# A change to a kernel

A Trainium2 kernel in raw Bass. Each change is traced through the code before it is run; then its result is given, and at the end why.

## The inputs

From the reference program:

~~~python
kernel_name = 'mk_seq_postln_d1_jaxref_r4_444ed0'
_drawn_inputs = setup_inputs
def setup_inputs(seed: int=0):
    np.random.seed(seed)
    _w = jnp.asarray
    def _L0_attn_setup():
        import jax, jax.numpy as jnp
        import numpy as np
        STAGES = 3
        CAUSAL = True
        def sine_positional_encoding(T, D, dtype=jnp.float32):
            pos = jnp.arange(T, dtype=dtype)[:, None]
            i = jnp.arange(D)[None, :]
            angle = pos / jnp.power(jnp.asarray(10000.0, dtype), (2 * (i // 2)).astype(dtype) / D)
            return jnp.where(i % 2 == 0, jnp.sin(angle), jnp.cos(angle))
        key = jax.random.key(seed)
        kX, kWp, kbp, kWf, kbf = jax.random.split(key, 5)
        B, T, D = (4, 1024, 256)
        X = jax.random.normal(kX, (B, T, D), dtype=jnp.float32)
        Wp = jax.random.normal(kWp, (D, (STAGES + 1) * D), dtype=jnp.float32) / np.sqrt(D)
        bp = jnp.zeros(((STAGES + 1) * D,), dtype=jnp.float32)
        Wf = jax.random.normal(kWf, (D, STAGES * D), dtype=jnp.float32) / np.sqrt(D)
        bf = jnp.zeros((STAGES * D,), dtype=jnp.float32)
        return {'X': X, 'Wp': Wp, 'bp': bp, 'Wf': Wf, 'bf': bf}
    _L0_attn_in = _L0_attn_setup()
    def _L0_ffn_setup():
        import jax, jax.numpy as jnp
        import numpy as np
        DIM = 256
        HIDDEN = 768
        SCALE = 1.0 / 127.0
        def _dequant(w_int, dtype):
            return w_int.astype(dtype) * jnp.asarray(SCALE, dtype)
        key = jax.random.key(seed)
        k_x, k_g, k_u, k_d = jax.random.split(key, 4)
        x = jax.random.normal(k_x, (4, 512, DIM), dtype=jnp.float32)
        w_gate = jax.random.randint(k_g, (HIDDEN, DIM), -127, 128, dtype=jnp.int32)
        w_up = jax.random.randint(k_u, (HIDDEN, DIM), -127, 128, dtype=jnp.int32)
        w_down = jax.random.randint(k_d, (DIM, HIDDEN), -127, 128, dtype=jnp.int32)
        return {'x': x, 'w_gate': w_gate, 'w_up': w_up, 'w_down': w_down}
    _L0_ffn_in = _L0_ffn_setup()
    _d = {'L0_attn_X': _L0_attn_in['X'], 'L0_attn_Wp': _L0_attn_in['Wp'], 'L0_attn_bp': _L0_attn_in['bp'], 'L0_attn_Wf': _L0_attn_in['Wf'], 'L0_attn_bf': _L0_attn_in['bf'], 'L0_ffn_w_gate': _L0_ffn_in['w_gate'], 'L0_ffn_w_up': _L0_ffn_in['w_up'], 'L0_ffn_w_down': _L0_ffn_in['w_down']}
    _x0 = _d['L0_attn_X']
    _d['L0_attn_X'] = jax.random.normal(jax.random.fold_in(jax.random.key(seed), 1), (4, 2048, 256), dtype=_x0.dtype)
    del _x0
    return _d
def setup_inputs(seed=0):
    import zlib
    import numpy as np
    out = dict(_drawn_inputs(seed))
    spreads = {'L0_attn_bp': (0.0, 0.1), 'L0_attn_bf': (0.0, 0.1)}
    factors = {}
    for name, (base, spread) in spreads.items():
        noise = np.random.default_rng([zlib.crc32(name.encode()), seed]).standard_normal(out[name].shape)
        drawn = base * np.exp(spread * noise) if base else spread * noise
        out[name] = jnp.asarray(drawn.astype(out[name].dtype))
    for name, factor in factors.items():
        out[name] = (out[name] * factor).astype(out[name].dtype)
    return out
~~~

## The kernel

This version passes the check below. Parts that the changes do not touch are left out, as marked.

~~~python
from contextlib import ExitStack
import numpy as np
import concourse.bass as bass
from concourse import mybir
F32 = mybir.dt.float32
F16 = mybir.dt.float16
I32 = mybir.dt.int32
ALU = mybir.AluOpType
ACT = mybir.ActivationFunctionType
AX_X = mybir.AxisListType.X
P = 128
SEG = (4, 8, 12, 15, 16)
LAG = 2
NB, T, D = 4, 2048, 256
NS = 3
NA = T // P
NG, CG = 4, 64
NSUB, CS = 4, 16
W = NB * CG
SW = NB * CS
PIECES = ((0, SW // 2), (SW // 2, SW)) + tuple((u * SW, (u + 1) * SW) for u in range(1, NSUB))
KT = D // P
NL = 2 * P
HID = 768
HM = HID // P
NTOK = NB * P
EPS = 1e-5
BSC = 2.0 ** -3
XS = 2.0 ** 10
HS = 2.0 ** -2
QS = 1.0 / 127.0
def program(nc, XT, X, WPG, BPG, WF, BFC, BFR, POSR, EF, EI, STEP, SEL, FLIP, ONES, IDENT, WGT, WUT, WDT, OUT):
    fscr = nc.dram_tensor("filter_rows", [NS * D, NL * 2], F16)
    y3scr = nc.dram_tensor("attn_out", [NG, P, NA * W], F32)
    fscr_ap, y3_ap = fscr.ap(), y3scr.ap()
    whole = ExitStack()
    wg = whole.enter_context(nc.sbuf_tensor("wg", [P, KT, HID], F16))
    wu = whole.enter_context(nc.sbuf_tensor("wu", [P, KT, HID], F16))
    wd = whole.enter_context(nc.sbuf_tensor("wd", [P, HM, D], F16))
    w_in = whole.enter_context(nc.semaphore("w_in"))
    w_cast = whole.enter_context(nc.semaphore("w_cast"))
    with ExitStack() as ctx:
        def sb(name, shape, dt=F32):
            return ctx.enter_context(nc.sbuf_tensor(name, shape, dt))
        def sem(name):
            return ctx.enter_context(nc.semaphore(name))
        def psum(name):
            return ctx.enter_context(nc.psum_tensor(name, [P, 512], F32))
        xp = sb("xp", [P, NA, NS + 1, W])
        yh = sb("yh", [P, NA, W], F16)
# ... lines 51 to 53 left out
        ei = sb("ei", [P, 2, T])
        step = sb("step", [P, NA - 1, P // 2], F16)
        sel = sb("sel", [P, NA, P], F16)
        flip = sb("flip", [P, P], F16)
        wf = sb("wf", [P, 2, NS * D])
        wp = sb("wp", [P, KT, NG, (NS + 1) * CG])
        bp = sb("bp", [P, NG, (NS + 1) * CG])
        bfr = sb("bfr", [P, NS * D])
        bfc = sb("bfc", [P, NS * D // P])
        xt = sb("xt", [P, 2, KT, NB, P])
        prod = sb("prod", [P, 2, 2, 2 * W])
        gz = sb("gz", [P, 3, 2, W])
        pv = sb("pv", [P, W])
        pb = sb("pb", [P, W], F16)
        junk = sb("junk", [P, 4, W], F16)
        nrm = sb("nrm", [P, len(SEG)])
        nsum = sb("nsum", [P, 1])
        ebits = sb("ebits", [P, 1], I32)
        scl = sb("scl", [P, 1], I32)
        iscl = sb("iscl", [P, 1], I32)
        ones = sb("ones", [P, P])
        spare = toep[:].rearrange("p u c l -> p (u c l)")
        posr = spare[:, 0:4 * P].bitcast(F32).rearrange("p (h l) -> p h l", h=2)
        ftmp = spare[:, 4 * P:4 * P + 2 * NS * D].bitcast(F32)
        frow = spare[:, 4 * P + 2 * NS * D:4 * P + 2 * NS * D + 6 * 2 * NL].rearrange("p (m l h) -> p m l h", m=6, h=2)
        wi = xp[:, 10:15].rearrange("p a s w -> p (a s w)").bitcast(I32)[:, 0:6 * HID].rearrange("p (q h) -> p q h", q=3)
        bank = [psum(f"bank{i}") for i in range(8)]
        b_state, b_copy, b_pre = bank[4], bank[5:7], bank[7]
        dsum = xp[:, :, 0, :].bitcast(F16).rearrange("p a (u h w) -> p a u h w", u=NSUB, h=2)
        scale = scl[:, 0:1].bitcast(F32)
        unscale = iscl[:, 0:1].bitcast(F32)
        s_const = sem("s_const")
        s_wf = sem("s_wf")
        s_tab = sem("s_tab")
        f_done = sem("f_done")
        f_zero = sem("f_zero")
        f_tmp = sem("f_tmp")
        f_hi = sem("f_hi")
        f_rows = sem("f_rows")
        f_stored = sem("f_stored")
        xt_in = [sem(f"xt_in{k}") for k in range(2)]
        toep_in = [sem(f"toep_in{k}") for k in range(NSUB)]
        proj_done = sem("proj_done")
        proj_used = sem("proj_used")
        nrm_part = sem("nrm_part")
        nrm_ready = sem("nrm_ready")
        norm_done = sem("norm_done")
        ebits_ready = sem("ebits_ready")
        scale_ready = sem("scale_ready")
# ... lines 103 to 116 left out
        gated = sem("gated")
# ... lines 118 to 120 left out
        def _(sp):
            for k in range(4):
                sp.sem_inc(y3_out[k], 16)
            sp.dma_start(wf[:], WF).then_inc(s_wf, 16)
            sp.dma_start(posr[:], POSR).then_inc(s_wf, 16)
            sp.dma_start(bfc[:], BFC).then_inc(s_wf, 16)
            for a in range(2):
                sp.dma_start(xt[:, a], XT[:, :, a]).then_inc(xt_in[a], 16)
            sp.wait_ge(f_rows, 6)
            sp.dma_start(fscr_ap.rearrange("(m p) l -> p m l", p=P),
                         frow[:].rearrange("p m l h -> p m (l h)")).then_inc(f_stored, 16)
            sp.dma_start(wi[:, 0].rearrange("p (k h) -> p k h", k=KT), WGT).then_inc(w_in, 16)
            sp.dma_start(wi[:, 1].rearrange("p (k h) -> p k h", k=KT), WUT).then_inc(w_in, 16)
            sp.dma_start(wi[:, 2].rearrange("p (k h) -> p k h", k=HM), WDT).then_inc(w_in, 16)
            sp.wait_ge(f_stored, 16)
            with sp.Fori(0, NG) as g:
                for a in range(2, NA):
                    sp.wait_ge(proj_done, g * NA + a - 1 + 1)
                    sp.dma_start(xt[:, a % 2], XT[:, :, a]).then_inc(xt_in[a % 2], 16)
                with sp.Fori(0, NS) as i:
                    n = g * NS + i
                    for u in range(NSUB):
                        sp.wait_ge(toep_done, n * NSUB + u + 1)
                        src = bass.AP(tensor=fscr_ap.tensor, offset=(i * D + g * CG + u * CS) * (2 * NL),
                                      ap=[[2, P], [2 * NL, CS], [1, 2 * P]])
                        sp.dma_start(toep[:, u], src).then_inc(toep_in[u], 16)
                for a in range(2):
                    sp.wait_ge(proj_done, g * NA + NA + 1)
                    sp.dma_start(xt[:, a], XT[:, :, a]).then_inc(xt_in[a], 16)
                for q in range(4):
                    sp.wait_ge(gated, g * NS * NA + (NS - 1) * NA + 4 * q + 4 + 1)
                    sp.dma_start(y3_ap[bass.ds(g, 1)].rearrange("o p (a w) -> p (o a) w", w=W)[:, 4 * q:4 * q + 4],
                                 xp[:, 4 * q:4 * q + 4, 0]).then_inc(y3_out[q], 16)
            for q in range(4):
                sp.wait_ge(y3_out[q], (NG + 1) * 16)
            for a in range(2):
                sp.wait_ge(xt_in[a], (NG * NA // 2 + 1) * 16)
        @block.tensor
        def _(pe):
# ... lines 160 to 163 left out
            for m in range(6):
                for h in range(2):
                    mm = pe.matmul(bank[m][:, 0:P], wf[:, h, m * P:(m + 1) * P],
                                   posr[:, h, :], start=(h == 0), stop=(h == 1))
                mm.then_inc(f_done, 1)
            pe.wait_ge(s_const, 48)
            pe.wait_ge(f_tmp, 6)
            with pe.Fori(0, NG) as g:
                for a in range(NA):
                    pair = 2 - 2 * (a % 2)
                    pe.wait_ge(proj_used, g * NA + max(a - 1, 0) + 1)
                    if a == 1:
                        pe.wait_ge(gated, g * NS * NA + 1)
                    pe.wait_ge(xt_in[a % 2], g * (NA // 2 * 16) + (a // 2 + 1) * 16)
                    for b in range(NB):
                        for k in range(KT):
                            mm = pe.matmul(bank[pair + b // 2][:, (b % 2) * W:(b % 2 + 1) * W],
                                           xt[:, a % 2, k, b, :], wp[:, k, bass.ds(g, 1), :],
                                           start=(k == 0), stop=(k == KT - 1))
                    mm.then_inc(proj_done, 1)
                with pe.Fori(0, NS) as i:
                    n = g * NS + i
                    pe.wait_ge(nrm_ready, n + 1)
                    pe.matmul(b_pre[:, 0:1], ones[:], nsum[:], start=True, stop=True).then_inc(norm_done, 1)
                    for u in range(NSUB):
# ... lines 189 to 191 left out
                        for c in range(CS):
                            if c == 0 or (u == 0 and c == CS // 2):
                                piece = u + 2 if u else c // (CS // 2) + 1
                                pe.wait_ge(yh_ready, n * len(PIECES) + piece)
                                pe.wait_ge(yl_ready, n * len(PIECES) + piece)
                            lag = toep[:, u, c, :].rearrange("p (t h) -> p h t", h=2)
                            cols = slice((u * CS + c) * NB, (u * CS + c + 1) * NB)
# ... lines 199 to 201 left out
                            mm = pe.matmul(dst, lag[:, 1], yh[:, :, cols], start=False, stop=True)
                        mm.then_inc(toep_done, 1)
                    pe.wait_ge(s_tab, 96)
                    for k in range(NA + LAG):
                        if k < NA - 1:
                            pe.wait_ge(st_copied, n * (NA - 1) + k + 1)
                            for q, (e, y) in enumerate(((0, yh), (0, yl), (2, yh))):
                                for h in range(2):
                                    mm = pe.matmul(b_state[:, h * W:(h + 1) * W], ef[:, k, e + h, :], y[:, k, :],
                                                   start=(k == 0 and q == 0 and h == 0),
                                                   stop=(k == NA - 2 and q == 2), skip_group_check=True)
                            mm.then_inc(st_done, 1)
                        if k == 0:
                            for a in range(NA - 1):
                                for y in (yh, yl):
                                    mm = pe.matmul(b_pre[0:P // 2, 0:W], step[:, a, :], y[:, a, :],
                                                   start=(a == 0 and y is yh), stop=(a == NA - 2 and y is yl))
                            mm.then_inc(pre_done, 1)
                        if k >= LAG:
                            a = k - LAG
                            dst = bank[a % 2][:, 0:W]
                            if a <= 1:
                                pe.wait_ge(toep_low, n * NSUB + NSUB)
                            else:
                                pe.wait_ge(gated, n * NA + a - 1 + 1)
                            for h in range(2):
                                mm = pe.matmul(dst, flip[:], dsum[:, a, :, h, :],
                                               start=(h == 0), stop=(h == 1 and a == 0))
                            if a >= 1:
                                if a == 1:
                                    pe.wait_ge(pb_ready, n + 1)
                                pe.matmul(dst, sel[0:P // 2, a, :], pb[0:P // 2, :], start=False, stop=False)
                                pe.wait_ge(gz_ready, n * (NA - 1) + a + 1)
                                for h in range(2):
                                    mm = pe.matmul(dst, ei[:, h, a * P:(a + 1) * P], gz[:, (a - 1) % 3, h, :],
                                                   start=False, stop=(h == 1))
                            mm.then_inc(inv_done, 1)
        @block.scalar
        def _(act):
            act.sem_inc(nrm_part, len(SEG))
            act.sem_inc(st_copied, 1)
            act.dma_start(wp[:], WPG).then_inc(s_const, 16)
            act.dma_start(bp[:], BPG.partition_broadcast(P)).then_inc(s_const, 16)
            act.dma_start(ones[:], ONES).then_inc(s_const, 16)
            act.dma_start(bfr[:], BFR.partition_broadcast(P)).then_inc(s_tab, 16)
            act.dma_start(step[:], STEP).then_inc(s_tab, 16)
            act.dma_start(sel[:], SEL).then_inc(s_tab, 16)
            act.dma_start(flip[:], FLIP).then_inc(s_tab, 16)
            act.dma_start(ef[:], EF).then_inc(s_tab, 16)
            act.dma_start(ei[:], EI).then_inc(s_tab, 16)
            for m in range(6):
                act.wait_ge(f_tmp, m + 1)
                act.wait_ge(f_zero, 1)
                nc.scalar.activation(frow[:, m, 0:P, 0], ftmp[:, m * P:(m + 1) * P], ACT.Copy).then_inc(f_hi, 1)
            act.wait_ge(w_in, 48)
            for wt, q in ((wg, 0), (wu, 1), (wd, 2)):
                nc.scalar.activation(wt[:].rearrange("p k h -> p (k h)"), wi[:, q], ACT.Copy).then_inc(w_cast, 1)
            def square(seg, before):
                act.wait_ge(nrm_part, before + len(SEG))
                first, end = (0,) + SEG, SEG
                nc.scalar.activation(junk[:, 0:end[seg] - first[seg]], xp[:, first[seg]:end[seg], 0, :], ACT.Square,
                                     accum_out=nrm[:, seg:seg + 1]).then_inc(nrm_part, 1)
            with act.Fori(0, NG) as g:
                for seg, end in enumerate(SEG):
                    act.wait_ge(proj_used, g * NA + end + 1)
                    square(seg, g * (len(SEG) * (NS + 1)) + seg)
                with act.Fori(0, NS) as i:
                    n = g * NS + i
                    squares = g * (len(SEG) * (NS + 1)) + i * len(SEG) + len(SEG)
                    act.wait_ge(scale_ready, n + 1)
                    for c0, c1 in PIECES:
                        nc.scalar.activation(yh[:, :, c0:c1], xp[:, :, 0, c0:c1], ACT.Copy,
                                             scale=scale).then_inc(yh_ready, 1)
                    for u in range(NSUB):
                        act.wait_ge(toep_done, n * NSUB + u + 1 + NSUB)
                        for h in range(2):
                            cols = slice(h * SW // 2, (h + 1) * SW // 2)
                            last = nc.scalar.activation(
                                dsum[:, :, u, 0, cols].rearrange("p a (c b) -> p c a b", b=NB),
                                bank[2 * (u % 2) + h][:, :].rearrange("p (c a b) -> p c a b", c=8, b=NB), ACT.Copy)
                        last.then_inc(toep_high, 1)
                    for k in range(NA - 1):
                        act.wait_ge(st_done, n * (NA - 1) + k + 1)
                        act.wait_ge(mult_done, n * (NA - 1) + max(k - 1, 0) + 1)
                        nc.scalar.copy(b_copy[k % 2][:, :], b_state[:, :]).then_inc(st_copied, 1)
                        if k == 1:
                            act.wait_ge(pv_ready, n + 1)
                            nc.scalar.activation(pb[0:P // 2, :], pv[0:P // 2, :], ACT.Copy).then_inc(pb_hi, 1)
                        if k in (7, 11):
                            seg = (k - 7) // 4
                            act.wait_ge(gated, n * NA + SEG[seg] + 1)
                            square(seg, squares + seg)
                    for seg in (2, 3, 4):
                        act.wait_ge(gated, n * NA + SEG[seg] + 1)
                        square(seg, squares + seg)
        @block.vector
        def _(dve):
            dve.sem_inc(gated, 1)
            dve.sem_inc(proj_used, 1)
            dve.sem_inc(mult_done, 1)
            nc.vector.memset(frow[:, :, P:NL, :], 0.0).then_inc(f_zero, 1)
            dve.wait_ge(s_wf, 48)
            for m in range(6):
                dve.wait_ge(f_done, m + 1)
                nc.vector.tensor_scalar(ftmp[:, m * P:(m + 1) * P], bank[m][:, 0:P],
                                        bfc[:, m:m + 1], None, ALU.add).then_inc(f_tmp, 1)
            for m in range(6):
                dve.wait_ge(f_hi, m + 1)
                nc.vector.tensor_tensor(frow[:, m, 0:P, 1], ftmp[:, m * P:(m + 1) * P],
                                        frow[:, m, 0:P, 0], ALU.subtract).then_inc(f_rows, 1)
            dve.wait_ge(s_const, 48)
            with dve.Fori(0, NG) as g:
                for a in range(NA):
                    if a % 4 == 0:
                        dve.wait_ge(y3_out[a // 4], g * 16 + 16)
                        dve.wait_ge(nrm_part, g * (len(SEG) * (NS + 1)) + (a // 4 + 1 if a < 12 else len(SEG)))
                    if a == 10:
                        dve.wait_ge(w_cast, 3)
                    dve.wait_ge(proj_done, g * NA + a + 1 + 1)
                    for h in range(2):
                        last = nc.vector.tensor_tensor(
                            xp[:, a].rearrange("p s (c b) -> p (s c) b", b=NB)[:, :, 2 * h:2 * h + 2],
                            bank[2 - 2 * (a % 2) + h][:, :].rearrange("p (b c) -> p c b", b=2),
                            bp[:, bass.ds(g, 1), :].rearrange("p o c -> p (o c)").unsqueeze(2).broadcast_to(
                                [P, (NS + 1) * CG, 2]), ALU.add)
                    last.then_inc(proj_used, 1)
                with dve.Fori(0, NS) as i:
                    n = g * NS + i
                    dve.wait_ge(nrm_part, g * (len(SEG) * (NS + 1)) + i * len(SEG) + 2 * len(SEG))
                    nc.vector.tensor_reduce(nsum[:], nrm[:], AX_X, ALU.add).then_inc(nrm_ready, 1)
                    dve.wait_ge(norm_done, n + 1)
                    nc.vector.tensor_scalar(ebits[:], b_pre[:, 0:1].bitcast(I32), 24, None,
                                            ALU.logical_shift_right).then_inc(ebits_ready, 1)
                    dve.wait_ge(ebits_ready, n + 1)
                    nc.vector.tensor_scalar(scl[:], ebits[:], -float(1 << 23), float(199 << 23), ALU.mult, ALU.add)
# ... lines 337 to 339 left out
                    for q, (c0, c1) in enumerate(PIECES):
                        dve.wait_ge(yh_ready, n * len(PIECES) + q + 1)
                        nc.vector.scalar_tensor_tensor(
                            out=yl[:, :, c0:c1], in0=xp[:, :, 0, c0:c1], scalar=scale,
                            in1=yh[:, :, c0:c1], op0=ALU.mult, op1=ALU.subtract).then_inc(yl_ready, 1)
                    def spread(t, rep):
                        v = t.unsqueeze(1).unsqueeze(3).broadcast_to([P, rep, CG, NB])
                        return v
# ... lines 348 to 357 left out
                    for k in range(NA + LAG):
# ... lines 359 to 367 left out
                        if k == 0:
                            dve.wait_ge(pre_done, n + 1)
                            nc.vector.scalar_tensor_tensor(
                                out=pv[0:P // 2, :].rearrange("p (c b) -> p c b", b=NB),
                                in0=b_pre[0:P // 2, 0:W].rearrange("p (c b) -> p c b", b=NB), scalar=BSC,
                                in1=bfr[0:P // 2, bass.ds(i * D + g * CG, CG)].unsqueeze(2).broadcast_to(
                                    [P // 2, CG, NB]), op0=ALU.mult, op1=ALU.mult).then_inc(pv_ready, 1)
                        if k == 1:
                            dve.wait_ge(pb_hi, n + 1)
                            nc.vector.tensor_tensor(pb[32:64, :], pv[32:64, :], pb[32:64, :],
                                                    ALU.subtract).then_inc(pb_ready, 1)
                        if k >= LAG:
                            a = k - LAG
                            dve.wait_ge(inv_done, n * NA + a + 1 + 1)
                            nc.vector.scalar_tensor_tensor(
                                out=xp[:, a, 0, :], in0=bank[a % 2][:, 0:W], scalar=unscale,
                                in1=xp[:, a, bass.ds(i + 1, 1), :].rearrange("p o w -> p (o w)"),
                                op0=ALU.mult, op1=ALU.mult).then_inc(gated, 1)
        @block.gpsimd
        def _(pool):
            pool.sem_inc(gz_ready, 1)
            with pool.Fori(0, NG) as g:
                with pool.Fori(0, NS) as i:
                    n = g * NS + i
                    for k in range(NA - 1):
                        pool.wait_ge(mult_done, n * (NA - 1) + k + 1 + 1)
                        pool.wait_ge(inv_done, n * NA + max(k - 1, 0) + 1)
                        pa, pbt = prod[:, k % 2, 0], prod[:, k % 2, 1]
                        nc.gpsimd.tensor_tensor(gz[:, k % 3, 0], pa[:, 0:W], pbt[:, W:2 * W], ALU.add)
                        nc.gpsimd.tensor_tensor(gz[:, k % 3, 1], pbt[:, 0:W], pa[:, W:2 * W],
                                                ALU.subtract).then_inc(gz_ready, 1)
    with ExitStack() as ctx:
        def sb(name, shape, dt=F32):
            return ctx.enter_context(nc.sbuf_tensor(name, shape, dt))
        def sem(name):
            return ctx.enter_context(nc.semaphore(name))
        def psum(name):
            return ctx.enter_context(nc.psum_tensor(name, [P, 512], F32))
        ident = sb("ident", [P, P])
        ya = sb("ya", [P, 2, NG, W])
        xr = sb("xr", [P, 2, NB, D])
        x1 = sb("x1", [P, 2, NB, D])
        x1n = sb("x1n", [P, 3, NB, D])
        xh = sb("xh", [P, 2, KT, NTOK], F16)
        xl = sb("xl", [P, 2, KT, NTOK], F16)
        sg = sb("sg", [P, 3, NTOK])
# ... lines 414 to 423 left out
        tick = sb("tick", [P, 1])
        b_t = [psum(f"bt{k}") for k in range(KT)]
        b_g = [psum(f"bg{k}") for k in range(2)]
        b_u = [psum(f"bu{k}") for k in range(2)]
        b_d = [psum(f"bd{k}") for k in range(2)]
        id_in = sem("id_in")
        ya_in = [sem(f"ya_in{k}") for k in range(2)]
        xr_in = [sem(f"xr_in{k}") for k in range(2)]
        x1_ready = sem("x1_ready")
        stats = sem("stats")
        mean_ready = sem("mean_ready")
        var_ready = sem("var_ready")
        rstd = sem("rstd")
# ... lines 437 to 456 left out
        def _(sp):
            for par in range(2):
                sp.sem_inc(out_done[par], 16)
            def load(k, par):
                sp.dma_start(ya[:, par], yview[:, bass.ds(k, 1)].rearrange("p o g w -> p (o g) w")).then_inc(ya_in[par], 16)
                sp.dma_start(xr[:, par], xview[:, bass.ds(k, 1)].rearrange("p o b d -> p (o b) d")).then_inc(xr_in[par], 16)
            load(0, 0)
            load(1, 1)
            for k in range(3):
                sp.wait_ge(x1_ready, k + 1)
                load(k + 2, k % 2)
            def store(k, par):
                sp.wait_ge(oo_ready, k * NB + NB + 1)
                sp.dma_start(oview[:, bass.ds(k, 1)].rearrange("p o b d -> p (o b) d"), oo[:, par]).then_inc(out_done[par], 16)
            with sp.Fori(0, NA // 2 - 3) as kk:
                for par in range(2):
                    k = kk * 2 + par
                    sp.wait_ge(x1_ready, k + 4)
                    load(k + 5, 1 - par)
                    store(k, par)
            for k in range(NA - 6, NA):
                if k + 5 < NA:
                    sp.wait_ge(x1_ready, k + 4)
                    load(k + 5, 1 - k % 2)
                store(k, k % 2)
            sp.wait_ge(out_done[0], (NA // 2 + 1) * 16)
            sp.wait_ge(out_done[1], (NA // 2 + 1) * 16)
        def rounds(fori, body):
            with fori(0, 2) as q:
                for r in range(1, 7):
                    body(q * 6 + r, r % 2, r % 3)
            for k in range(13, NA):
                body(k, k % 2, k % 3)
        def ahead(k, d):
            return not isinstance(k, int) or k + d < NA
        def first(k):
            return isinstance(k, int) and k == 0
        def add_x(eng, r2):
            eng.tensor_tensor(x1[:, r2].rearrange("p b (g c) -> p b g c", g=NG),
                              ya[:, r2].rearrange("p g (c b) -> p b g c", b=NB),
                              xr[:, r2].rearrange("p b (g c) -> p b g c", g=NG), ALU.add).then_inc(x1_ready, 1)
        def count1(k):
            return 3 if first(k) else k * 2 + 2
        def count2(k):
            return k * 2 + 3 if ahead(k, 2) else NA + k
        @block.tensor
        def _(pe):
            def transposes(k, r3):
                pe.wait_ge(x1n_ready, k * NB + NB)
                if not first(k):
                    pe.wait_ge(xl_ready, k * KT)
                for t in range(KT):
                    for b in range(NB):
                        mm = pe.transpose(b_t[t][:, b * P:(b + 1) * P], x1n[:, r3, b, t * P:(t + 1) * P], ident[:])
                    mm.then_inc(tr_done, 1)
            def gate_up(k, r2, m):
                for wt, bk, free, done in ((wg, b_g, sg_ready, g_done), (wu, b_u, hf_ready, u_done)):
                    if m >= 2 or not first(k):
                        pe.wait_ge(free, k * HM + m - 1)
                    for t in range(KT):
                        for y in (xh, xl):
                            mm = pe.matmul(bk[m % 2][:, :], wt[:, t, m * P:(m + 1) * P], y[:, r2, t, :],
                                           start=(t == 0 and y is xh), stop=(t == KT - 1 and y is xl))
                    mm.then_inc(done, 1)
            def down(k, r2):
                pe.wait_ge(hh_ready, k * HM + HM)
                pe.wait_ge(hl_ready, k * HM + HM)
                pe.wait_ge(zz_ready, k * 2 + 1)
                for b in range(NB):
                    for m in range(HM):
                        for h in (hh, hl):
                            mm = pe.matmul(b_d[b // 2][:, (b % 2) * D:(b % 2 + 1) * D],
                                           h[:, r2, m, b * P:(b + 1) * P], wd[:, m, :],
                                           start=(m == 0 and h is hh), stop=(m == HM - 1 and h is hl))
                    if b % 2:
                        mm.then_inc(d_done, 1)
            def step(k, r2, r3):
                pe.wait_ge(xh_ready, k * KT + KT)
                pe.wait_ge(xl_ready, k * KT + KT)
                for m in range(HM):
                    gate_up(k, r2, m)
                    if m == 1:
                        if ahead(k, 1):
                            transposes(k + 1, (r3 + 1) % 3)
                        if not first(k):
                            down(k - 1, 1 - r2)
            pe.wait_ge(id_in, 16)
            transposes(0, 0)
            step(0, 0, 0)
            rounds(pe.Fori, step)
            down(NA - 1, (NA - 1) % 2)
        @block.scalar
        def _(act):
            def split_x(k, par):
                act.wait_ge(tr_done, k * KT + KT)
                for t in range(KT):
                    nc.scalar.activation(xh[:, par, t, :], b_t[t][:, :], ACT.Copy, scale=XS).then_inc(xh_ready, 1)
            def silu(k, m):
                act.wait_ge(g_done, k * HM + m + 1)
                if m >= 3 or not first(k):
                    act.wait_ge(hf_ready, k * HM + m - 2)
                nc.scalar.activation(sg[:, m % 3, :], b_g[m % 2][:, :], ACT.Silu, scale=QS / XS).then_inc(sg_ready, 1)
            def high(k, r2, m):
                act.wait_ge(hf_ready, k * HM + m + 1)
                nc.scalar.activation(hh[:, r2, m, :], hf[:, m % 3, :], ACT.Copy).then_inc(hh_ready, 1)
            def step(k, r2, r3):
                silu(k, 0)
                silu(k, 1)
                high(k, r2, 0)
                if ahead(k, 1):
                    split_x(k + 1, 1 - r2)
                high(k, r2, 1)
                silu(k, 2)
                for m in range(3, HM):
                    silu(k, m)
                    high(k, r2, m - 1)
                high(k, r2, HM - 1)
            act.dma_start(ident[:], IDENT).then_inc(id_in, 16)
            split_x(0, 0)
            step(0, 0, 0)
            rounds(act.Fori, step)
        @block.vector
        def _(dve):
            def row_stats(src, slot, count):
                for b in range(NB):
# ... lines 582 to 588 left out
            def normalise(dst, src, slot, count, done):
                dve.wait_ge(rstd, count)
                for b in range(NB):
                    nc.vector.tensor_scalar(dst[:, b, :], src[:, b, :], mv[:, slot, b, 0:1], rs[:, slot, b:b + 1],
                                            ALU.subtract, ALU.mult).then_inc(done, 1)
            def stats1(k, r2, count):
                dve.wait_ge(x1_ready, k + 1)
                row_stats(x1[:, r2], 0, count)
            def norm1(k, r2, r3, count):
                normalise(x1n[:, r3], x1[:, r2], 0, count, x1n_ready)
            def split_x(k, r2):
                for t in range(KT):
                    dve.wait_ge(xh_ready, k * KT + t + 1)
                    nc.vector.scalar_tensor_tensor(out=xl[:, r2, t, :], in0=b_t[t][:, :], scalar=XS,
                                                   in1=xh[:, r2, t, :], op0=ALU.mult,
                                                   op1=ALU.subtract).then_inc(xl_ready, 1)
            def product(k, m):
                dve.wait_ge(u_done, k * HM + m + 1)
                dve.wait_ge(sg_ready, k * HM + m + 1)
                if m >= 3 or not first(k):
                    dve.wait_ge(hl_ready, k * HM + m - 2)
                nc.vector.scalar_tensor_tensor(out=hf[:, m % 3, :], in0=b_u[m % 2][:, :], scalar=HS * QS / XS,
                                               in1=sg[:, m % 3, :], op0=ALU.mult,
                                               op1=ALU.mult).then_inc(hf_ready, 1)
# ... lines 613 to 620 left out
            def stats2(k, count):
                dve.wait_ge(zz_ready, k * 2 + 2 + 1)
                row_stats(zz, 1, count)
            def norm2(k, r2, free, count):
                dve.wait_ge(out_done[r2], free)
                normalise(oo[:, r2], zz, 1, count, oo_ready)
            def step(k, r2, r3):
                free = 0 if first(k) else ((k - 1 - (1 - r2)) * 8 + 16)
                product(k, 0)
                product(k, 1)
                if ahead(k, 1):
                    split_x(k + 1, 1 - r2)
                if ahead(k, 2):
                    stats1(k + 2, r2, count1(k))
                if not first(k):
                    sum2(k - 1, (r3 + 2) % 3)
                product(k, 2)
                if ahead(k, 2):
                    if not first(k):
                        dve.wait_ge(zz_ready, k * 2 + 1)
                    norm1(k + 2, r2, (r3 + 2) % 3, count1(k))
                product(k, 3)
                if not first(k):
                    stats2(k - 1, count2(k))
                product(k, 4)
                product(k, 5)
                if not first(k):
                    norm2(k - 1, 1 - r2, free, count2(k))
# ... lines 649 to 666 left out
        def _(pool):
            def add(k, r2):
                pool.wait_ge(ya_in[r2], (k - r2) * 8 + 16)
                pool.wait_ge(xr_in[r2], (k - r2) * 8 + 16)
                add_x(nc.gpsimd, r2)
            def root(slot, count):
                pool.wait_ge(mean_ready, count)
                nc.gpsimd.tensor_tensor(rs[:, slot], mv[:, slot, :, 1], epst[:], ALU.add).then_inc(var_ready, 1)
                pool.wait_ge(var_ready, count)
                nc.gpsimd.tensor_tensor(rs[:, slot], rs[:, slot], mhalf[:], ALU.pow).then_inc(rstd, 1)
            def low(k, r2, m):
                pool.wait_ge(hh_ready, k * HM + m + 1)
                nc.gpsimd.tensor_tensor(hl[:, r2, m, :], hf[:, m % 3, :], hh[:, r2, m, :],
                                        ALU.subtract).then_inc(hl_ready, 1)
            def step(k, r2, r3):
                low(k, r2, 0)
                low(k, r2, 1)
                if ahead(k, 2):
                    root(0, count1(k))
                if ahead(k, 3):
                    pool.wait_ge(x1n_ready, k * NB + 2 * NB)
                    add(k + 3, 1 - r2)
                low(k, r2, 2)
                low(k, r2, 3)
                if not first(k):
                    root(1, count2(k))
                low(k, r2, 4)
                low(k, r2, 5)
            pool.wait_ge(const_ready, 1)
            root(0, 1)
            root(0, 2)
            pool.wait_ge(x1n_ready, NB)
            add(2, 0)
            step(0, 0, 0)
            rounds(pool.Fori, step)
            root(1, 2 * NA)
    whole.close()
def tables():
    k = np.arange(P)
    period = np.power(np.float32(10000.0), (2 * k).astype(np.float32) / np.float32(D)).astype(np.float32)
    t = np.arange(T)
    lag_angle = (t[:P, None].astype(np.float32) / period[None, :]).astype(np.float32).astype(np.float64)
    angle = t[:, None].astype(np.float64) / period[None, :].astype(np.float64)
    sin, cos = np.sin(angle), np.cos(angle)
    posr = np.stack([np.sin(lag_angle).T, np.cos(lag_angle).T], 1).astype(np.float32)
    high = [x.astype(np.float16) for x in (cos, sin)]
    low = [(x - h.astype(np.float64)).astype(np.float16) for x, h in zip((cos, sin), high)]
    ef = np.stack(high + low, 0).reshape(4, NA, P, P)[:, :NA - 1].transpose(2, 1, 0, 3)
    ei = np.stack([sin.T, cos.T], 1).astype(np.float32)
    row = np.arange(P)
    step = np.zeros((P, NA - 1, P // 2), np.float16)
    sel = np.zeros((P, NA, P), np.float16)
    for a in range(NA):
        if a < NA - 1:
            step[:, a, (row[:P // 2] % 32 < NA) & (row[:P // 2] % 32 > a)] = 1
        sel[[a, 32 + a], a, :] = 1 / BSC
    flip = (np.eye(P)[::-1]).astype(np.float16)
    return posr[:, :, ::-1], np.ascontiguousarray(ef), ei, step, sel, flip
def kernel(L0_attn_X, L0_attn_Wp, L0_attn_bp, L0_attn_Wf, L0_attn_bf, L0_ffn_w_gate, L0_ffn_w_up, L0_ffn_w_down):
    import concourse.bacc as bacc
    from concourse.bass_utils import run_bass_kernel_spmd
    X = np.asarray(L0_attn_X)
    posr, ef, ei, step, sel, flip = tables()
    def by_group(w):
        return w.reshape(w.shape[:-1] + (NS + 1, NG, CG)).swapaxes(-3, -2).reshape(w.shape[:-1] + (NG, (NS + 1) * CG))
# ... lines 732 to 749 left out
    for name, a in arrays.items():
        ins[f"in_{name}"] = np.ascontiguousarray(a)
        args.append(nc.dram_tensor(f"in_{name}", a.shape, mybir.dt.from_np(a.dtype), kind="ExternalInput").ap())
    args.append(nc.dram_tensor("out_x", [NB, T, D], F32, kind="ExternalOutput").ap())
# ... lines 754 to 757 left out
~~~

## The check

Each version is built for the chip and then run in the instruction-level simulator with its race detector on. The run must end, and the outputs must be finite and agree with the reference within bounds. A version can fail by a data race, a semaphore race, a deadlock, NaN or inf, wrong values, a read of memory that it has not written, or a refusal by the build. The simulator fills memory that was never written with NaN and refuses most reads of bytes that still belong to an earlier tile.

## Change 1, to the kernel above

~~~diff
--- before.py
+++ after.py
@@ -5,15 +5,18 @@
 F32 = mybir.dt.float32
 F16 = mybir.dt.float16
 I32 = mybir.dt.int32
+F32R = mybir.dt.float32r
 ALU = mybir.AluOpType
 ACT = mybir.ActivationFunctionType
 AX_X = mybir.AxisListType.X
 P = 128
 SEG = (4, 8, 12, 15, 16)
+EARLY = 2
 LAG = 2
 NB, T, D = 4, 2048, 256
 NS = 3
 NA = T // P
+SQ = len(SEG) * NS + EARLY
 NG, CG = 4, 64
 NSUB, CS = 4, 16
 W = NB * CG
@@ -33,12 +36,6 @@
     fscr = nc.dram_tensor("filter_rows", [NS * D, NL * 2], F16)
     y3scr = nc.dram_tensor("attn_out", [NG, P, NA * W], F32)
     fscr_ap, y3_ap = fscr.ap(), y3scr.ap()
-    whole = ExitStack()
-    wg = whole.enter_context(nc.sbuf_tensor("wg", [P, KT, HID], F16))
-    wu = whole.enter_context(nc.sbuf_tensor("wu", [P, KT, HID], F16))
-    wd = whole.enter_context(nc.sbuf_tensor("wd", [P, HM, D], F16))
-    w_in = whole.enter_context(nc.semaphore("w_in"))
-    w_cast = whole.enter_context(nc.semaphore("w_cast"))
     with ExitStack() as ctx:
         def sb(name, shape, dt=F32):
             return ctx.enter_context(nc.sbuf_tensor(name, shape, dt))
@@ -57,6 +54,7 @@
         flip = sb("flip", [P, P], F16)
         wf = sb("wf", [P, 2, NS * D])
         wp = sb("wp", [P, KT, NG, (NS + 1) * CG])
+        wps = sb("wps", [P, 2, KT, (NS + 1) * CG], F32R)
         bp = sb("bp", [P, NG, (NS + 1) * CG])
         bfr = sb("bfr", [P, NS * D])
         bfc = sb("bfc", [P, NS * D // P])
@@ -65,7 +63,7 @@
         gz = sb("gz", [P, 3, 2, W])
         pv = sb("pv", [P, W])
         pb = sb("pb", [P, W], F16)
-        junk = sb("junk", [P, 4, W], F16)
+        xs = sb("xs", [P, NB, 2, KT, P], F32R)
         nrm = sb("nrm", [P, len(SEG)])
         nsum = sb("nsum", [P, 1])
         ebits = sb("ebits", [P, 1], I32)
@@ -76,9 +74,9 @@
         posr = spare[:, 0:4 * P].bitcast(F32).rearrange("p (h l) -> p h l", h=2)
         ftmp = spare[:, 4 * P:4 * P + 2 * NS * D].bitcast(F32)
         frow = spare[:, 4 * P + 2 * NS * D:4 * P + 2 * NS * D + 6 * 2 * NL].rearrange("p (m l h) -> p m l h", m=6, h=2)
-        wi = xp[:, 10:15].rearrange("p a s w -> p (a s w)").bitcast(I32)[:, 0:6 * HID].rearrange("p (q h) -> p q h", q=3)
         bank = [psum(f"bank{i}") for i in range(8)]
         b_state, b_copy, b_pre = bank[4], bank[5:7], bank[7]
+        junk = yh[:, 0:4]
         dsum = xp[:, :, 0, :].bitcast(F16).rearrange("p a (u h w) -> p a u h w", u=NSUB, h=2)
         scale = scl[:, 0:1].bitcast(F32)
         unscale = iscl[:, 0:1].bitcast(F32)
@@ -93,6 +91,12 @@
         f_stored = sem("f_stored")
         xt_in = [sem(f"xt_in{k}") for k in range(2)]
         toep_in = [sem(f"toep_in{k}") for k in range(NSUB)]
+        wp_hi = sem("wp_hi")
+        wp_lo = sem("wp_lo")
+        x_hi = sem("x_hi")
+        x_lo = sem("x_lo")
+        x_lo_dve = sem("x_lo_dve")
+        x_used = sem("x_used")
         proj_done = sem("proj_done")
         proj_used = sem("proj_used")
         nrm_part = sem("nrm_part")
@@ -129,13 +133,11 @@
             sp.wait_ge(f_rows, 6)
             sp.dma_start(fscr_ap.rearrange("(m p) l -> p m l", p=P),
                          frow[:].rearrange("p m l h -> p m (l h)")).then_inc(f_stored, 16)
-            sp.dma_start(wi[:, 0].rearrange("p (k h) -> p k h", k=KT), WGT).then_inc(w_in, 16)
-            sp.dma_start(wi[:, 1].rearrange("p (k h) -> p k h", k=KT), WUT).then_inc(w_in, 16)
-            sp.dma_start(wi[:, 2].rearrange("p (k h) -> p k h", k=HM), WDT).then_inc(w_in, 16)
             sp.wait_ge(f_stored, 16)
             with sp.Fori(0, NG) as g:
                 for a in range(2, NA):
-                    sp.wait_ge(proj_done, g * NA + a - 1 + 1)
+                    sp.wait_ge(x_lo, (g * NA + a - 1) * (NB - 1))
+                    sp.wait_ge(x_lo_dve, g * NA + a - 1)
                     sp.dma_start(xt[:, a % 2], XT[:, :, a]).then_inc(xt_in[a % 2], 16)
                 with sp.Fori(0, NS) as i:
                     n = g * NS + i
@@ -145,10 +147,11 @@
                                       ap=[[2, P], [2 * NL, CS], [1, 2 * P]])
                         sp.dma_start(toep[:, u], src).then_inc(toep_in[u], 16)
                 for a in range(2):
-                    sp.wait_ge(proj_done, g * NA + NA + 1)
+                    sp.wait_ge(x_lo, (g * NA + NA) * (NB - 1))
+                    sp.wait_ge(x_lo_dve, g * NA + NA)
                     sp.dma_start(xt[:, a], XT[:, :, a]).then_inc(xt_in[a], 16)
                 for q in range(4):
-                    sp.wait_ge(gated, g * NS * NA + (NS - 1) * NA + 4 * q + 4 + 1)
+                    sp.wait_ge(gated, g * NS * NA + NS * NA + 4 * q + 4 + 1)
                     sp.dma_start(y3_ap[bass.ds(g, 1)].rearrange("o p (a w) -> p (o a) w", w=W)[:, 4 * q:4 * q + 4],
                                  xp[:, 4 * q:4 * q + 4, 0]).then_inc(y3_out[q], 16)
             for q in range(4):
@@ -169,17 +172,24 @@
             pe.wait_ge(s_const, 48)
             pe.wait_ge(f_tmp, 6)
             with pe.Fori(0, NG) as g:
+                pe.wait_ge(wp_lo, g + 1)
                 for a in range(NA):
                     pair = 2 - 2 * (a % 2)
                     pe.wait_ge(proj_used, g * NA + max(a - 1, 0) + 1)
                     if a == 1:
-                        pe.wait_ge(gated, g * NS * NA + 1)
-                    pe.wait_ge(xt_in[a % 2], g * (NA // 2 * 16) + (a // 2 + 1) * 16)
+                        pe.wait_ge(gated, g * NS * NA + NA + 1)
                     for b in range(NB):
+                        if b < NB - 1:
+                            pe.wait_ge(x_lo, (g * NA + a) * (NB - 1) + b + 1)
+                        else:
+                            pe.wait_ge(x_lo_dve, g * NA + a + 1)
                         for k in range(KT):
-                            mm = pe.matmul(bank[pair + b // 2][:, (b % 2) * W:(b % 2 + 1) * W],
-                                           xt[:, a % 2, k, b, :], wp[:, k, bass.ds(g, 1), :],
-                                           start=(k == 0), stop=(k == KT - 1))
+                            for q, (hx, hw) in enumerate(((0, 0), (0, 1), (1, 0))):
+                                mm = pe.matmul(bank[pair + b // 2][:, (b % 2) * W:(b % 2 + 1) * W],
+                                               xs[:, b, hx, k, :], wps[:, hw, k, :],
+                                               start=(k == 0 and q == 0), stop=(k == KT - 1 and q == 2))
+                        if b < NB - 1:
+                            mm.then_inc(x_used, 1)
                     mm.then_inc(proj_done, 1)
                 with pe.Fori(0, NS) as i:
                     n = g * NS + i
@@ -223,7 +233,7 @@
                             if a <= 1:
                                 pe.wait_ge(toep_low, n * NSUB + NSUB)
                             else:
-                                pe.wait_ge(gated, n * NA + a - 1 + 1)
+                                pe.wait_ge(gated, n * NA + NA + a - 1 + 1)
                             for h in range(2):
                                 mm = pe.matmul(dst, flip[:], dsum[:, a, :, h, :],
                                                start=(h == 0), stop=(h == 1 and a == 0))
@@ -253,21 +263,35 @@
                 act.wait_ge(f_tmp, m + 1)
                 act.wait_ge(f_zero, 1)
                 nc.scalar.activation(frow[:, m, 0:P, 0], ftmp[:, m * P:(m + 1) * P], ACT.Copy).then_inc(f_hi, 1)
-            act.wait_ge(w_in, 48)
-            for wt, q in ((wg, 0), (wu, 1), (wd, 2)):
-                nc.scalar.activation(wt[:].rearrange("p k h -> p (k h)"), wi[:, q], ACT.Copy).then_inc(w_cast, 1)
             def square(seg, before):
                 act.wait_ge(nrm_part, before + len(SEG))
                 first, end = (0,) + SEG, SEG
                 nc.scalar.activation(junk[:, 0:end[seg] - first[seg]], xp[:, first[seg]:end[seg], 0, :], ACT.Square,
                                      accum_out=nrm[:, seg:seg + 1]).then_inc(nrm_part, 1)
             with act.Fori(0, NG) as g:
-                for seg, end in enumerate(SEG):
-                    act.wait_ge(proj_used, g * NA + end + 1)
-                    square(seg, g * (len(SEG) * (NS + 1)) + seg)
+                act.wait_ge(proj_done, g * NA + 1)
+                nc.scalar.activation(wps[:, 0], wp[:, :, bass.ds(g, 1), :].rearrange("p k o c -> p k (o c)"),
+                                     ACT.Copy).then_inc(wp_hi, 1)
+                for a in range(NA):
+                    act.wait_ge(xt_in[a % 2], g * (NA // 2 * 16) + (a // 2 + 1) * 16)
+                    for b in range(NB):
+                        if a >= 1:
+                            if b < NB - 1:
+                                act.wait_ge(x_used, (g * NA + a - 1) * (NB - 1) + b + 1)
+                            else:
+                                act.wait_ge(proj_done, g * NA + a + 1)
+                        nc.scalar.activation(xs[:, b, 0], xt[:, a % 2, :, b, :], ACT.Copy).then_inc(x_hi, 1)
+                    if a in (6, 10):
+                        seg = (a - 6) // 4
+                        act.wait_ge(proj_used, g * NA + SEG[seg] + 1)
+                        square(seg, g * SQ + seg)
                 with act.Fori(0, NS) as i:
                     n = g * NS + i
-                    squares = g * (len(SEG) * (NS + 1)) + i * len(SEG) + len(SEG)
+                    squares = g * SQ + i * len(SEG) + EARLY
+                    for seg in range(EARLY, len(SEG)):
+                        act.wait_ge(proj_used, g * NA + SEG[seg] + 1)
+                        act.wait_ge(gated, n * NA + SEG[seg] + 1)
+                        square(seg, squares + seg - EARLY)
                     act.wait_ge(scale_ready, n + 1)
                     for c0, c1 in PIECES:
                         nc.scalar.activation(yh[:, :, c0:c1], xp[:, :, 0, c0:c1], ACT.Copy,
@@ -289,14 +313,11 @@
                             nc.scalar.activation(pb[0:P // 2, :], pv[0:P // 2, :], ACT.Copy).then_inc(pb_hi, 1)
                         if k in (7, 11):
                             seg = (k - 7) // 4
-                            act.wait_ge(gated, n * NA + SEG[seg] + 1)
-                            square(seg, squares + seg)
-                    for seg in (2, 3, 4):
-                        act.wait_ge(gated, n * NA + SEG[seg] + 1)
-                        square(seg, squares + seg)
+                            act.wait_ge(gated, n * NA + NA + SEG[seg] + 1)
+                            square(seg, squares + len(SEG) - EARLY + seg)
         @block.vector
         def _(dve):
-            dve.sem_inc(gated, 1)
+            dve.sem_inc(gated, NA + 1)
             dve.sem_inc(proj_used, 1)
             dve.sem_inc(mult_done, 1)
             nc.vector.memset(frow[:, :, P:NL, :], 0.0).then_inc(f_zero, 1)
@@ -312,11 +333,12 @@
             dve.wait_ge(s_const, 48)
             with dve.Fori(0, NG) as g:
                 for a in range(NA):
+                    dve.wait_ge(x_hi, (g * NA + a) * NB + NB)
+                    nc.vector.tensor_tensor(xs[:, NB - 1, 1], xt[:, a % 2, :, NB - 1, :],
+                                            xs[:, NB - 1, 0].bitcast(F32), ALU.subtract).then_inc(x_lo_dve, 1)
                     if a % 4 == 0:
                         dve.wait_ge(y3_out[a // 4], g * 16 + 16)
-                        dve.wait_ge(nrm_part, g * (len(SEG) * (NS + 1)) + (a // 4 + 1 if a < 12 else len(SEG)))
-                    if a == 10:
-                        dve.wait_ge(w_cast, 3)
+                        dve.wait_ge(nrm_part, g * SQ + len(SEG))
                     dve.wait_ge(proj_done, g * NA + a + 1 + 1)
                     for h in range(2):
                         last = nc.vector.tensor_tensor(
@@ -327,7 +349,7 @@
                     last.then_inc(proj_used, 1)
                 with dve.Fori(0, NS) as i:
                     n = g * NS + i
-                    dve.wait_ge(nrm_part, g * (len(SEG) * (NS + 1)) + i * len(SEG) + 2 * len(SEG))
+                    dve.wait_ge(nrm_part, g * SQ + i * len(SEG) + EARLY + 2 * len(SEG) - EARLY)
                     nc.vector.tensor_reduce(nsum[:], nrm[:], AX_X, ALU.add).then_inc(nrm_ready, 1)
                     dve.wait_ge(norm_done, n + 1)
                     nc.vector.tensor_scalar(ebits[:], b_pre[:, 0:1].bitcast(I32), 24, None,
@@ -387,6 +409,14 @@
         def _(pool):
             pool.sem_inc(gz_ready, 1)
             with pool.Fori(0, NG) as g:
+                pool.wait_ge(wp_hi, g + 1)
+                nc.gpsimd.tensor_tensor(wps[:, 1], wp[:, :, bass.ds(g, 1), :].rearrange("p k o c -> p k (o c)"),
+                                        wps[:, 0].bitcast(F32), ALU.subtract).then_inc(wp_lo, 1)
+                for a in range(NA):
+                    for b in range(NB - 1):
+                        pool.wait_ge(x_hi, (g * NA + a) * NB + b + 1)
+                        nc.gpsimd.tensor_tensor(xs[:, b, 1], xt[:, a % 2, :, b, :], xs[:, b, 0].bitcast(F32),
+                                                ALU.subtract).then_inc(x_lo, 1)
                 with pool.Fori(0, NS) as i:
                     n = g * NS + i
                     for k in range(NA - 1):
@@ -404,6 +434,11 @@
         def psum(name):
             return ctx.enter_context(nc.psum_tensor(name, [P, 512], F32))
         ident = sb("ident", [P, P])
+        wi = sb("wi", [P, 3, 2 * HID], I32)
+        wq = sb("wq", [P, 3, 2 * HID], F16)
+        wg = wq[:, 0].rearrange("p (k h) -> p k h", k=KT)
+        wu = wq[:, 1].rearrange("p (k h) -> p k h", k=KT)
+        wd = wq[:, 2].rearrange("p (k h) -> p k h", k=HM)
         ya = sb("ya", [P, 2, NG, W])
         xr = sb("xr", [P, 2, NB, D])
         x1 = sb("x1", [P, 2, NB, D])
@@ -427,6 +462,8 @@
         b_u = [psum(f"bu{k}") for k in range(2)]
         b_d = [psum(f"bd{k}") for k in range(2)]
         id_in = sem("id_in")
+        w_in = [sem(f"w_in{q}") for q in range(3)]
+        w_cast = sem("w_cast")
         ya_in = [sem(f"ya_in{k}") for k in range(2)]
         xr_in = [sem(f"xr_in{k}") for k in range(2)]
         x1_ready = sem("x1_ready")
@@ -462,6 +499,7 @@
                 sp.dma_start(xr[:, par], xview[:, bass.ds(k, 1)].rearrange("p o b d -> p (o b) d")).then_inc(xr_in[par], 16)
             load(0, 0)
             load(1, 1)
+            sp.dma_start(wi[:, 2].rearrange("p (k h) -> p k h", k=HM), WDT).then_inc(w_in[2], 16)
             for k in range(3):
                 sp.wait_ge(x1_ready, k + 1)
                 load(k + 2, k % 2)
@@ -542,6 +580,7 @@
                             down(k - 1, 1 - r2)
             pe.wait_ge(id_in, 16)
             transposes(0, 0)
+            pe.wait_ge(w_cast, 3)
             step(0, 0, 0)
             rounds(pe.Fori, step)
             down(NA - 1, (NA - 1) % 2)
@@ -572,7 +611,13 @@
                     high(k, r2, m - 1)
                 high(k, r2, HM - 1)
             act.dma_start(ident[:], IDENT).then_inc(id_in, 16)
-            split_x(0, 0)
+            act.dma_start(wi[:, 0].rearrange("p (k h) -> p k h", k=KT), WGT).then_inc(w_in[0], 16)
+            act.dma_start(wi[:, 1].rearrange("p (k h) -> p k h", k=KT), WUT).then_inc(w_in[1], 16)
+            for q in range(3):
+                if q == 1:
+                    split_x(0, 0)
+                act.wait_ge(w_in[q], 16)
+                nc.scalar.activation(wq[:, q], wi[:, q], ACT.Copy).then_inc(w_cast, 1)
             step(0, 0, 0)
             rounds(act.Fori, step)
         @block.vector
@@ -700,7 +745,6 @@
             step(0, 0, 0)
             rounds(pool.Fori, step)
             root(1, 2 * NA)
-    whole.close()
 def tables():
     k = np.arange(P)
     period = np.power(np.float32(10000.0), (2 * k).astype(np.float32) / np.float32(D)).astype(np.float32)
~~~

### Trace

1. The hunks in order.
- Constants: F32R, EARLY=2, SQ = 5*3+2 = 17. The outer `wg`, `wu`, `wd`, `w_in`, `w_cast` go.
- New `wps` [P,2,KT,256] and `xs` [P,NB,2,KT,P], both F32R. `junk` becomes `yh[:, 0:4]`, and `wi` leaves `xp`. New semaphores: wp_hi, wp_lo, x_hi, x_lo, x_lo_dve, x_used.
- SP: weight loads removed, xt reloads wait on x_lo and x_lo_dve, gated count shifted.
- PE: waits wp_lo, x_lo and x_lo_dve, uses three products per k, increments x_used, gated counts shifted.
- ACT: casts wp into `wps[:, 0]` and xt into `xs[:, b, 0]`, squares rearranged, weight casts removed.
- DVE: initial gated NA+1, low part of batch 3, nrm_part counts.
- Pool: low part of wp and of batches 0..2.
- Second section: `wi`, `wq`, w_in[3], w_cast, loads and casts.

2. Space. Added: wps 4096 B, xs 8192 B. Removed: weights 9216 B, junk 2048 B. Net +1024 B. With yl at 8192, toep at 32768 and ef at 15360 (inferred from their uses): xp 65536 + yh/yl 16384 + toep 32768 + ef 15360 + ei 16384 + step/sel/flip 6272 + wf 6144 + wp 8192 + wps 4096 + bp 4096 + bfr/bfc 3096 + xt 8192 + prod 8192 + gz 6144 + pv/pb 1536 + xs 8192 + ones 512 + about 32 of small ones, roughly 211124 B. The SBUF page of the Trainium skill gives about 208 KiB usable, 212992 B. It fits if those inferred shapes hold.

3. gated. The base goes from 1 to 17. SP needs g*48+48+4q+5; the supply after tile 4q+3 of the third stage is 17+g*48+32+4q+4, the same number. PE at a>=2 needs n*16+16+a; the supply is 17+n*16+(a-1), equal. ACT's late squares with n=0 need end+1, at most 17, which the base meets; with n=1 they need 17+end, which is stage 0 complete through that segment. These counts agree.

4. nrm_part, base 5. Group 0: squares 0 and 1 give 7, then three give 10. DVE waits 0+0+2+10-2 = 10. Then k=7 waits squares+3+0+5 = 10 and k=11 waits 11, giving 12; stage 1 adds three for 15, and DVE waits 15. After stage 2 there are 5+2+15 = 22 = 17+5, which is DVE's wait at g=1. The `nrm` rewrites come after scale_ready, hence after the reduce. No mismatch.

5. Can `junk` in yh destroy live data? The square at k=7 follows st_done for k=7. PE has by then finished state matmuls 0..7, the pre matmuls and all Toeplitz matmuls, and the skill says matmuls complete in program order. yh[:,0:4] is dead then. DVE's yl reads of yh precede yl_ready, which PE waited for. Squares at stage start follow st_done k=14. Safe.

6. xs reuse. For a=1, b=0, ACT waits x_used >= 1, PE's completion of b=0 in tile 0. For b=3 it waits proj_done >= 2. The visible waits such as `g * NA + a + 1 + 1` need a base of 1 for proj_done, presumably in left-out PE lines 160-163. Pool and DVE overwrite the low half only after x_hi of the new tile, so they are behind the same waits. At tile 15, g=0: x_used >= 43 for b=0 and proj_done >= 16 for b=3, both supplied. At g=1, a=0, ACT has waited proj_done >= 17, all of group 0.

7. xt reload. SP at a=2 waits x_lo >= 3 and x_lo_dve >= 1: tile 0's low parts, each after its high part. At group end it waits 48 and 16. The xt_in counts for ACT are those PE used. That closes it.

8. Deadlock in the projection? DVE tile a waits x_hi first, ACT's b=3 of tile a waits only for PE's tile a-1, and PE's tile a waits proj_used for tile a-2. ACT at a=6 waits for proj_used 5, four tiles; at a=10, eight. DVE's nrm_part waits in the projection use only g*17+5. No cycle.

9. Who writes `wp` before its new readers? The writer is `act.dma_start(wp[:], WPG).then_inc(s_const, 16)`. Formerly only PE read it, after `pe.wait_ge(s_const, 48)`. Now ACT reads it in `nc.scalar.activation(wps[:, 0], wp[...])`, and Pool in `nc.gpsimd.tensor_tensor(wps[:, 1], wp[...], ...)`. Is either behind s_const? ACT's waits before the first cast are f_tmp 1..6, f_zero 1 and proj_done >= 1.

10. Following each back. f_zero comes from a DVE memset at the start. f_tmp comes from DVE after s_wf 48 and f_done; s_wf counts wf, posr and bfc only. f_done comes from PE matmuls over wf and posr, printed before `pe.wait_ge(s_const, 48)`. The DVE s_const wait follows f_rows, and no ACT wait rests on anything after it. For g=0, proj_done >= 1 is met by the base value: no real projection can have run, since PE's first one waits wp_lo >= 1, which itself comes from this cast. The base increment sits in lines 160-163, ahead of the s_const wait, if that is where it is; the left-out lines are not guessed at beyond that.

11. Could issue order save it, ACT having issued the DMA itself? The DMA page of the Trainium skill puts the data's arrival only at the full completion increment, and DMA engines run on their own. So a 1 MiB write into wp and ACT's read of it are unordered. Pool's wait on wp_hi inherits the same gap. PE's and DVE's s_const waits sit on other queues and do not hold ACT. The gap stays open.

12. Second section. `wq` is read by PE after w_cast 3; ACT's `split_x(0, 0)` needs tr_done, given before PE waits on w_cast. Each w_in[q] reaches 16 once. No cycle. The F32R outputs are written by ACT, Pool and DVE as F32R tiles, read back bitcast to F32, and used in pairs of equal dtype on PE; the dropped low-by-low product is small.

13. Weighing. Everything counted agrees except one edge: the first `wps[:, 0]` cast reads `wp` with no wait on s_const on any path, and Pool repeats it. The missing order exists on every schedule, and the detector should meet it at the first group. If the DMA were also late, the read would see unwritten bytes, but whether it is late depends on timing. The forecast is a data race on wp.

Verdict before the run: it fails with a data race (chance of passing: 6 in 100).

### Result

The version failed with a data race.

~~~text
RaceCondition: Single-core race (core 0)
READ(wp) without proper synchronization with prior op WRITE(wp) that updates s_const to 16, but this READ only waited on s_const >= 0. The prior op is SDMA packets on HWDGE queue of Activation (qActDynamicHW) engines 0,1,2,3,4,5,6,7,8,9,10,11,12,13,14,15 (#0 on engine 0).
Prior Instruction I-1499 : ACT DMACopy out=[dt.float32@wp_set:[[2048, 128], [1, 2048]]] in=[dt.float32@in_WPG_set:[[2048, 128], [1, 2048]]] queue=qActDynamicHW mode=Copy oob_is_err=True cce_op=AluOpType.bypass single_packet=False ant_dge_precooked=True  update:S[s_const]+=16
Current Instruction I-1542 : ACT Activation out=[dt.float32r@wps_set:[[1024, 128], [1, 512]]] in=[dt.float32@wp_set:R[Activation_tmp_1540][[2048, 128], [1024, 2], [1, 256]], 0, 1, 0] func=ActivationFunctionType.Copy  update:S[wp_hi]++1
~~~

## Trying a fix

Steps 9 to 11 found this fault. I-1499 is the `wp` DMA that raises s_const; I-1542, the cast into `wps`, reads `wp` having waited only for 0. One ACT wait for 48 is needed, since three loads share s_const; Pool then inherits the order through wp_hi.

~~~diff
--- before.py
+++ after.py
@@ -269,4 +269,5 @@
                 nc.scalar.activation(junk[:, 0:end[seg] - first[seg]], xp[:, first[seg]:end[seg], 0, :], ACT.Square,
                                      accum_out=nrm[:, seg:seg + 1]).then_inc(nrm_part, 1)
+            act.wait_ge(s_const, 48)
             with act.Fori(0, NG) as g:
                 act.wait_ge(proj_done, g * NA + 1)
~~~

All three s_const increments come from DMAs that ACT issues before this wait, so 48 is reached without help from another engine and no cycle arises. Pool's read of `wp` follows wp_hi and is covered. No space or count changes. The remaining risk is a fault hidden behind the early stop: the reuse of yh as `junk`, the xs handoffs, the float32r values or the second section. Their printed counts agree, so a pass is likely. Chance of passing: 87 in 100.

The patched version passed the check.

The run confirms that the one ACT wait closes the race and that no second fault shows behind it in the simulator; the patched version was not run on a chip. It is a cure: both reads of `wp` now follow its full load. It gives up only that the first cast may precede the arrival of `bp` and `ones`, which share the semaphore. The printed code shows no other read of `wp`, and no hunk was tested alone.

## Why change 1 failed

The rule, as step 11 applies it: a DMA's data counts as landed at the full completion increment of a semaphore that orders the reader, not at its issue, even when reader and issuer are one engine. Before the change only PE read `wp`, after `pe.wait_ge(s_const, 48)`. A chip can be harmed, since nothing orders the load before the cast; whether the earlier filter work usually hides it was not run.

The trace in hindsight. Steps 9 to 11 decided it: they name the writer, follow ACT's waits back and reject issue order as protection. The Pool read that they name as a second exposure has no report of its own; in the patched version it follows ACT's wait through `wp_hi`. Step 2 rests on inferred shapes for `yl`, `toep` and `ef`, and steps 6 and 10 on an unseen base increment of proj_done. The patched version keeps those lines and passes, which settles the count doubts for the simulator; the build settles that the space suffices.

To carry over. When a change gives an engine a new read of DMA-loaded data, follow the waits that order this read back to the load's full semaphore count, even where the same engine issued the DMA. The order may also come through another engine's wait, as it does for Pool here.
